# A change to a kernel

A Trainium2 kernel in Tile for eight cores. Each change is traced through the code before it is run; then its result is given, and at the end why.

## The inputs

From the reference program:

~~~python
kernel_name = 'mk_vit_tower_postln_d1_tok_img768_r4_138674'
~~~

The reference program's inputs, by name, type and shape, before any split over the cores:

~~~text
x: bfloat16 [8, 3, 512, 192]
L0_tok_freq_bands: bfloat16 [6]
L0_tok_W: bfloat16 [192, 6912]
L0_attn_w_qkv: bfloat16 [576, 192]
L0_attn_b_qkv: bfloat16 [576]
L0_attn_w_proj: bfloat16 [192, 192]
L0_attn_b_proj: bfloat16 [192]
L0_ffn_gate_w: bfloat16 [8, 192]
L0_ffn_w13: bfloat16 [8, 1024, 192]
L0_ffn_w2: bfloat16 [8, 192, 512]
L0_ffn_norm_w: bfloat16 [8, 192]
~~~

## The kernel

This version passes the check below.

~~~python
import numpy as np
import concourse.bass as bass
from concourse import mybir
from concourse.kernels.custom_comms.mesh import tile_mesh_allgather_device
dt = mybir.dt
A = mybir.AluOpType
AF = mybir.ActivationFunctionType
AX = mybir.AxisListType
ET = mybir.EngineType
BF, F16, F32, I32 = dt.bfloat16, dt.float16, dt.float32, dt.int32
R8 = ("core_a", "core_b", "hbm")
ALL = [list(range(8))]
CAP = 1280.0
SLOTS = 64
SINSCALE = 6.2831845 / 65536.0
def input_shard_spec():
    return {
        "x": (R8, None, None, None),
        "L0_tok_W": (R8, None),
        "L0_ffn_w13": (R8, None, None),
        "L0_ffn_w2": (R8, None, None),
        "L0_ffn_norm_w": (R8, None),
    }
def kernel(tc, ins, outs):
    nc = tc.nc
    V, S, G, T, Y = nc.vector, nc.scalar, nc.gpsimd, nc.tensor, nc.sync
    out = outs[0]
    with tc.sbuf_pool(name="cst", bufs=1) as cst, tc.sbuf_pool(name="wk", bufs=2) as wk, \
            tc.psum_pool(name="big", bufs=2) as pbig, tc.psum_pool(name="sm", bufs=4) as psm:
        def C(shape, d, name):
            return cst.tile(shape, d, name=name)
        def W(shape, d, name, bufs=2):
            return wk.tile(shape, d, name=name, bufs=bufs)
        def SM(shape, d):
            return psm.tile(shape, d, name="sm")
        def BIG(shape=(128, 2, 512), d=F32):
            return pbig.tile(list(shape), d, name="big")
        x_s = C([128, 4, 576], BF, "x_s")
        xv = ins["x"][:, :, :, :].flatten().rearrange("(p t c) -> p t c", t=4, p=128)
        fqb = C([128, 6], BF, "fqb")
        w_s = C([96, 1536], BF, "w_s")
        w_r = C([24, 768], BF, "w_r")
        for j in range(4):
            (Y if j % 2 == 0 else S).dma_start(out=w_s[24 * j:24 * j + 24, :], in_=ins["L0_tok_W"][:, 1536 * j:1536 * j + 1536])
        S.dma_start(out=w_r[:], in_=ins["L0_tok_W"][:, 6144:6912])
        Y.dma_start(out=x_s[:, 0:2, :], in_=xv[:, 0:2, :])
        S.dma_start(out=fqb[:], in_=ins["L0_tok_freq_bands"][:].partition_broadcast(128))
        Y.dma_start(out=x_s[:, 2:4, :], in_=xv[:, 2:4, :])
        wq_s = C([96, 6, 192], BF, "wq_s")
        Y.dma_start(out=wq_s[:], in_=ins["L0_attn_w_qkv"][:, :].rearrange("(j p) c -> p j c", p=96))
        wp_s = C([96, 2, 192], BF, "wp_s")
        Y.dma_start(out=wp_s[:], in_=ins["L0_attn_w_proj"][:, :].rearrange("(j p) c -> p j c", p=96))
        idf = C([128, 128], F32, "idf")
        G.memset(idf[:], 0.0)
        G.affine_select(out=idf[:], in_=idf[:], compare_op=A.not_equal, fill=1.0, base=0, pattern=[[-1, 128]], channel_multiplier=1)
        idb = C([128, 128], BF, "idb")
        G.tensor_copy(idb[:], idf[:])
        off = C([128, 1], F32, "off")
        G.memset(off[0:64, :], 0.0)
        G.memset(off[64:128, :], 16384.0)
        qwa = C([128, 36, 32], BF, "qwa")
        qwb = C([65, 36, 32], BF, "qwb")
        hTa = C([128, 512], F16, "hTa")
        hTb = C([65, 512], F16, "hTb")
        oTa = C([128, 512], F16, "oTa")
        oTb = C([65, 512], F16, "oTb")
        fq = C([128, 6], F32, "fq")
        xT = C([128, 5, 512], BF, "xT")
        wv = w_s[:].rearrange("o (d k) -> o k d", k=12)
        wr = w_r[:].rearrange("o (d k) -> o k d", k=12)
        qkT = C([128, 2, 3, 512], F16, "qkT")
        Vt = C([128, 4, 12, 17], F16, "Vt")
        h32 = C([128, 4, 192], F32, "h32")
        wpa = C([128, 192], BF, "wpa")
        wpb = C([65, 192], BF, "wpb")
        PCS = [[0], [1, 2], [3, 4, 5]]
        mine = [C([128, 216 * len(p)], BF, f"wmine{k}") for k, p in enumerate(PCS)]
        ev = [C([128, 8, 216 * len(p)], BF, f"WT{k}") for k, p in enumerate(PCS)]
        WT = [e[:].rearrange("p r (j o) -> p r j o", o=24) for e in ev]
        WI = {i: (k, q) for k, p in enumerate(PCS) for q, i in enumerate(p)}
        dum = C([1, 1], F32, "dum")
        G.memset(dum[:], 0.0)
        deferred = []
        def x_transposes(hf):
            hs = slice(256 * hf, 256 * hf + 256)
            pa = BIG([128, 4, 256], BF)
            pb = SM([128, 256], BF)
            for tt in range(2):
                t = 2 * hf + tt
                c = slice(128 * tt, 128 * tt + 128)
                for d in range(4):
                    T.transpose(pa[:, d, c], x_s[:, t, 128 * d:128 * d + 128], idb[:])
                for s in range(2):
                    T.transpose(pb[64 * s:64 * s + 64, c], x_s[:, t, 512:576], idb[:])
            if hf == 0:
                S.copy(xT[:, 0:2, hs], pa[:, 0:2, :])
                V.tensor_copy(xT[:, 2:4, hs], pa[:, 2:4, :])
                V.tensor_copy(xT[:, 4, hs], pb[:])
            else:
                deferred.append(lambda: (V.tensor_copy(xT[:, 0:4, hs], pa[:]), V.tensor_copy(xT[:, 4, hs], pb[:])))
        def w_piece(pc):
            ps = SM([128, 9 * len(PCS[pc]), 24], BF)
            for q, i in enumerate(PCS[pc]):
                for s in range(2):
                    T.transpose(ps[:, 9 * q + 4 * s:9 * q + 4 * s + 4, :].rearrange("p j o -> p (j o)"), wv[:, 6 * s + i, :], idb[0:96, 0:96])
            for q, i in enumerate(PCS[pc]):
                for s in range(2):
                    T.transpose(ps[64 * s:64 * s + 64, 9 * q + 8, :], wr[:, 6 * s + i, :], idb[0:24, 0:24])
            if pc == 2:
                return lambda: V.tensor_copy(mine[pc][:], ps[:].rearrange("p j o -> p (j o)"))
            S.copy(mine[pc][:], ps[:].rearrange("p j o -> p (j o)"))
        def phase(hf, i, pool):
            hs = slice(256 * hf, 256 * hf + 256)
            ph = W([128, 9, 256], I32, "ph", 3)
            V.tensor_scalar(ph[:, 0:4, :], xT[:, 0:4, hs], fq[:, i:i + 1], None, A.mult)
            if not pool:
                V.tensor_scalar(ph[:, 4:8, :], xT[:, 0:4, hs], fq[:, i:i + 1], 16384.0, A.mult, A.add)
                V.tensor_scalar(ph[:, 8, :], xT[:, 4, hs], fq[:, i:i + 1], off[:, 0:1], A.mult, A.add)
            else:
                V.tensor_scalar(ph[:, 4:6, :], xT[:, 0:2, hs], fq[:, i:i + 1], 16384.0, A.mult, A.add)
                G.tensor_scalar(ph[:, 6:8, :], xT[:, 2:4, hs], fq[:, i:i + 1], 16384.0, A.mult, A.add)
                G.tensor_scalar(ph[:, 8, :], xT[:, 4, hs], fq[:, i:i + 1], off[:, 0:1], A.mult, A.add)
            return ph
        sins = []
        def sin(c, ph):
            ft = W([128, 9, 256], F16, "ft", 4)
            lo = ph[:].rearrange("p a b -> p (a b)").bitcast(dt.int16).rearrange("p (a b t) -> p a b t", t=2, b=256)[:, :, :, 0]
            if c == 0:
                parts = [(slice(0, 4), slice(0, 256)), (slice(4, 9), slice(0, 256))]
            elif c == 11:
                parts = [(slice(0, 9), slice(0, 128)), (slice(0, 9), slice(128, 256))]
            else:
                parts = [(slice(0, 9), slice(0, 256))]
            for a, b in parts:
                sins.append(S.activation(ft[:, a, b], lo[:, a, b], AF.Sin, scale=SINSCALE).ins)
            return ft
        def tok_mm(acc, i, ft):
            for tt in range(2):
                for j in range(9):
                    T.matmul(acc[:, tt, :], lhsT=ft[:, j, 128 * tt:128 * tt + 128], rhs=WT[WI[i][0]][:, :, 9 * WI[i][1] + j, :],
                             start=(i == 0 and j == 0 and tt == 0), stop=(i == 5 and j == 8), skip_group_check=True)
        def h_evac(hf, acc):
            h16 = W([128, 2, 192], F16, "h16")
            if hf == 0:
                V.tensor_copy(h16[:], acc[:])
            else:
                for tt in range(2):
                    V.tensor_copy(h16[:, tt, :], acc[:, tt, :])
            return h16
        def h_tr(hf, h16):
            hs = slice(256 * hf, 256 * hf + 256)
            ph = SM([128, 2, 256], F16)
            for tt in range(2):
                T.transpose(ph[:, 0, 128 * tt:128 * tt + 128], h16[:, tt, 0:128], idh[:])
                T.transpose(ph[0:64, 1, 128 * tt:128 * tt + 128], h16[:, tt, 128:192], idh[:])
            return lambda: (V.tensor_copy(hTa[:, hs], ph[:, 0, :]), V.tensor_copy(hTb[0:64, hs], ph[0:64, 1, :]))
        def qkv_qk(hf):
            hs = slice(256 * hf, 256 * hf + 256)
            for qd in range(3):
                ps = SM([128, 2, 256], F32)
                for w in range(2):
                    hsl = slice(12 * w + 4 * qd, 12 * w + 4 * qd + 4)
                    T.matmul(ps[:, w, :], lhsT=qwa[:, hsl, :].rearrange("p a b -> p (a b)"), rhs=hTa[:, hs], start=True, stop=False)
                    T.matmul(ps[:, w, :], lhsT=qwb[:, hsl, :].rearrange("p a b -> p (a b)"), rhs=hTb[:, hs], start=False, stop=True)
                V.tensor_copy(qkT[:, :, qd, hs], ps[:])
        def qkv_v(hf, acc):
            for tt in range(2):
                t = 2 * hf + tt
                ts = slice(128 * t, 128 * t + 128)
                ps = SM([128, 12, 17], F32)
                T.matmul(ps[:], lhsT=hTa[:, ts], rhs=qwa[:, 24:36, 0:17], start=True, stop=False)
                T.matmul(ps[:], lhsT=hTb[:, ts], rhs=qwb[:, 24:36, 0:17], start=False, stop=True)
                V.tensor_copy(Vt[:, t, :, :], ps[:])
            V.tensor_copy(h32[:, 2 * hf:2 * hf + 2, :], acc[:])
        def prep_attn():
            pa = SM([128, 36, 16], BF)
            pb = SM([64, 36, 16], BF)
            for j in range(6):
                T.transpose(pa[:, 6 * j:6 * j + 6, :].rearrange("p a b -> p (a b)"), wq_s[:, j, 0:128], idb[0:96, 0:96])
                T.transpose(pb[:, 6 * j:6 * j + 6, :].rearrange("p a b -> p (a b)"), wq_s[:, j, 128:192], idb[0:96, 0:96])
            return lambda: (V.tensor_copy(qwa[:, :, 0:16], pa[:]), V.tensor_copy(qwb[0:64, :, 0:16], pb[:]))
        def prep_proj():
            pa = SM([128, 192], BF)
            pb = SM([64, 192], BF)
            for j in range(2):
                T.transpose(pa[:, 96 * j:96 * j + 96], wp_s[:, j, 0:128], idb[0:96, 0:96])
                T.transpose(pb[:, 96 * j:96 * j + 96], wp_s[:, j, 128:192], idb[0:96, 0:96])
            return lambda: (V.tensor_copy(wpa[:], pa[:]), V.tensor_copy(wpb[0:64, :], pb[:]))
        exps = []
        groups = [(a, kp, hp) for a in range(2) for kp in range(2) for hp in range(6)]
        Sq, Pq, O = [], [], []
        def attn_s(a, kp, hp):
            qs = slice(256 * a, 256 * a + 256)
            Sx = BIG([128, 2, 2, 256])
            for kk in range(2):
                kt = 2 * kp + kk
                for j in range(2):
                    h = 2 * hp + j
                    p0 = 32 * (h % 4)
                    T.matmul(Sx[:, j, kk, :], lhsT=qkT[p0:p0 + 32, 1, h // 4, 128 * kt:128 * kt + 128],
                             rhs=qkT[p0:p0 + 32, 0, h // 4, qs], start=True, stop=True, tile_position=(p0, 0))
            return Sx
        def attn_e(Sx):
            P = W([128, 2, 2, 256], BF, "P", 4)
            with tc.issue_after(sins[-1]):
                exps.append(S.activation(P[:].rearrange("p a b c -> p (a b c)"), Sx[:].rearrange("p a b c -> p (a b c)"), AF.Exp, scale=0.25).ins)
            return P
        def attn_pv(a, kp, hp, P, O):
            for kk in range(2):
                kt = 2 * kp + kk
                for j in range(2):
                    h = 2 * hp + j
                    for qt in range(2):
                        T.matmul(O[:, qt, h, :], lhsT=P[:, j, kk, 128 * qt:128 * qt + 128], rhs=Vt[:, kt, h, 0:17],
                                 start=(kp == 0 and kk == 0 and h == 0 and qt == 0), stop=(kp == 1 and kk == 1), skip_group_check=True)
        chunks = [(0, 0), (0, 1), (1, 0), (1, 1)] + [(hf, i) for hf in range(2) for i in range(2, 6)]
        idh = C([128, 128], F16, "idh")
        G.tensor_copy(idh[:], idf[:])
        G.memset(hTb[64:65, :], 1.0)
        G.memset(oTb[64:65, :], 1.0)
        G.memset(qwa[:], 0.0)
        G.memset(qwb[:], 0.0)
        G.memset(qwb[64:65, 12:36, 16:17], 1.0)
        with tc.manual_schedule(engines={ET.PE, ET.DVE, ET.Activation, ET.Pool}):
            S.activation(dum[:], dum[:], AF.Sin)
            wrm = C([128, 512], BF, "wrm")
            V.memset(wrm[:], 0.0)
            pw0 = BIG()
            for k in range(7):
                T.matmul(pw0[:, k % 2, :], lhsT=wrm[:, 0:128], rhs=wrm[:], start=True, stop=True)
            V.tensor_scalar(fq[:], fqb[:], 65536.0, None, A.mult)
            w_piece(0)
            x_transposes(0)
            w_piece(1)
            wp2 = w_piece(2)
            phs = {0: phase(0, 0, False)}
            x_transposes(1)
            fts = {0: sin(0, phs[0])}
            phs[1] = phase(*chunks[1], False)
            wp2()
            deferred.pop()()
            accs = [SM([128, 2, 192], F32), SM([128, 2, 192], F32)]
            dl_ = {}
            def tok_step(c):
                hf, i = chunks[c]
                if c + 1 < 12:
                    fts[c + 1] = sin(c + 1, phs[c + 1])
                if c + 2 < 12:
                    phs[c + 2] = phase(*chunks[c + 2], c + 2 >= 5)
                if c == 4:
                    dl_["pw"]()
                if c == 8:
                    dl_["h16"] = h_evac(0, accs[0])
                if c == 9:
                    dl_["hq"]()
                tok_mm(accs[hf], i, fts[c])
                if c == 3:
                    dl_["pw"] = prep_attn()
                if c == 8:
                    dl_["hq"] = h_tr(0, dl_["h16"])
                if c == 9:
                    qkv_qk(0)
                if c == 10:
                    qkv_v(0, accs[0])
                    O.append(SM([128, 2, 12, 17], F32))
                    for g in range(2):
                        Sq.append(attn_s(*groups[g]))
                if c == 11:
                    for g in range(2):
                        Pq.append(attn_e(Sq[g]))
            with tc.collective(replica_groups=ALL, shared_outs=[e[:] for e in ev], sems=3) as cc:
                def send(k):
                    return cc.remote_dma_broadcast_einops(ev[k][:], mine[k][:], remote_sem=cc.sems[k], repeat="R p f -> S p R f")
                def recv(k, inc):
                    cc.wait_inc(cc.sems[k], inc, acquire=[ev[k][:]])
                i0 = send(0)
                i1 = send(1)
                recv(0, i0)
                recv(1, i1)
                i2 = send(2)
                recv(2, i2)
            Y.dma_start(out=qwb[64:65, :, 0:16], in_=ins["L0_attn_b_qkv"][:].rearrange("(a h d) -> a h d", a=1, d=16))
            Y.dma_start(out=wpb[64:65, :], in_=ins["L0_attn_b_proj"][:].unsqueeze(0))
            for c in range(12):
                tok_step(c)
            for g in range(2, 6):
                if g == 2:
                    h16 = h_evac(1, accs[1])
                Sq.append(attn_s(*groups[g]))
                if g == 2:
                    hq = h_tr(1, h16)
                    hq()
                if g == 3:
                    qkv_qk(1)
                if g == 4:
                    qkv_v(1, accs[1])
                Pq.append(attn_e(Sq[g]))
                attn_pv(*groups[g - 2], Pq[g - 2], O[0])
        g_s = C([8, 192], BF, "g_s")
        Y.dma_start(out=g_s[:], in_=ins["L0_ffn_gate_w"][:, :])
        w13_s = C([128, 8, 192], BF, "w13_s")
        ld = Y.dma_start(out=w13_s[:], in_=ins["L0_ffn_w13"][:, :, :].flatten().rearrange("(m p c) -> p m c", m=8, p=128))
        tc.add_manual_dep(ld.ins, sins[6].name, mybir.DependencyInfo(mybir.DependencyClass.Sync, mybir.DependencyReason.DATA), reason="after the W exchange")
        w2_s = C([96, 2, 512], BF, "w2_s")
        Y.dma_start(out=w2_s[:], in_=ins["L0_ffn_w2"][:, :, :].flatten().rearrange("(j p h) -> p j h", p=96, h=512))
        nwa = C([128, 1], BF, "nwa")
        nwb = C([128, 1], BF, "nwb")
        nwv = ins["L0_ffn_norm_w"][:, :].flatten().unsqueeze(1)
        Y.dma_start(out=nwa[:], in_=nwv[0:128, :])
        for k in range(2):
            Y.dma_start(out=nwb[64 * k:64 * k + 64, :], in_=nwv[128:192, :])
        pid = Y.partition_id()
        tab = np.zeros((8, 8, 8), np.float32)
        for r in range(8):
            tab[r, :r, :] = 1.0
        ltab = nc.inline_tensor(tab.reshape(8, 64))
        ltm = C([128, 8, 8], F32, "ltm")
        Y.dma_start(out=ltm[:].rearrange("p r e -> p (r e)"), in_=ltab[bass.ds(pid, 1), :].partition_broadcast(128).rearrange("p a f -> p (a f)"))
        ones = C([128, 128], BF, "ones")
        G.memset(ones[:], 1.0)
        ut = C([128, 128], BF, "ut")
        G.memset(ut[:], 1.0)
        G.affine_select(out=ut[:], in_=ut[:], compare_op=A.is_gt, fill=0.0, base=0, pattern=[[1, 128]], channel_multiplier=-1)
        uti = C([128, 128], BF, "uti")
        G.memset(uti[:], 1.0)
        G.affine_select(out=uti[:], in_=uti[:], compare_op=A.is_ge, fill=0.0, base=0, pattern=[[1, 128]], channel_multiplier=-1)
        iota = C([128, SLOTS], BF, "iota")
        G.iota(iota[:], pattern=[[1, SLOTS]], base=1, channel_multiplier=0, allow_small_or_imprecise_dtypes=True)
        gTa = C([128, 8], F32, "gTa")
        gTb = C([64, 8], F32, "gTb")
        EW = C([128, 8, 2304], F16, "EW")
        def prep_ffn():
            pa = SM([128, 8], BF)
            pb = SM([64, 8], BF)
            T.transpose(pa[:], g_s[:, 0:128], idb[0:8, 0:8])
            T.transpose(pb[:], g_s[:, 128:192], idb[0:8, 0:8])
            V.tensor_copy(gTa[:], pa[:])
            V.tensor_copy(gTb[:], pb[:])
            me = C([128, 2304], F16, "emine")
            ps = SM([128, 8, 128], BF)
            for m in range(8):
                T.transpose(ps[:, m, :], w13_s[:, m, 0:128], idb[:])
            V.tensor_scalar(me[:, 0:1024], ps[:].rearrange("p a b -> p (a b)"), nwa[:, 0:1], None, A.mult)
            ps = SM([128, 4, 128], BF)
            for m in range(8):
                p0 = 64 * (m // 4)
                T.transpose(ps[p0:p0 + 64, m % 4, :], w13_s[:, m, 128:192], idb[:])
            V.tensor_scalar(me[:, 1024:1536], ps[:].rearrange("p a b -> p (a b)"), nwb[:, 0:1], None, A.mult)
            ps = SM([128, 4, 192], BF)
            for k in range(4):
                for j in range(2):
                    T.transpose(ps[:, k, 96 * j:96 * j + 96], w2_s[:, j, 128 * k:128 * k + 128], idb[0:96, 0:96])
            V.tensor_copy(me[:, 1536:2304], ps[:].rearrange("p a b -> p (a b)"))
            tile_mesh_allgather_device(tc, EW[:], me[:], "R p f -> S p R f", replica_groups=ALL)
        def rsqrt(v, n, name):
            ti = W([128, n], I32, name + "_i")
            y = W([128, n], F32, name + "_y")
            q = W([128, n], F32, name + "_q")
            V.tensor_scalar(ti[:], v.bitcast(I32), 1, None, A.logical_shift_right)
            V.tensor_scalar(y[:].bitcast(I32), ti[:], -1.0, 1597463007.0, A.mult, A.add)
            for _ in range(2):
                V.scalar_tensor_tensor(q[:], y[:], -0.5, y[:], A.mult, A.mult)
                V.tensor_tensor(q[:], q[:], v, A.mult)
                V.scalar_tensor_tensor(y[:], q[:], 1.5, y[:], A.add, A.mult)
            return y
        x1 = C([128, 4, 192], F32, "x1")
        lg = C([128, 4, 8], F32, "lg")
        wgt = C([128, 4, 8], F32, "wgt")
        msk = C([128, 4, 10], BF, "msk")
        G.memset(msk[:], 0.0)
        z = C([128, 4, 256], F16, "z")
        Pm = W([128, 2, 8, 2 * SLOTS], F16, "ft", 4)
        zg = W([128, 2, 2, 8, 2 * SLOTS], F16, "ph", 3)
        def post_half(a, O):
            qs = slice(256 * a, 256 * a + 256)
            tl = slice(2 * a, 2 * a + 2)
            o16 = W([128, 2, 12, 16], F16, "o16")
            rec = W([128, 2, 12], F32, "rec")
            zs = W([128, 2, 12], F32, "zsum")
            V.tensor_copy(zs[:], O[:, :, :, 16])
            V.reciprocal(rec[:], zs[:])
            V.tensor_tensor(o16[:], O[:, :, :, 0:16], rec[:].unsqueeze(3).to_broadcast([128, 2, 12, 16]), A.mult)
            po = SM([128, 2, 256], F16)
            for qt in range(2):
                ov = o16[:, qt].rearrange("p h d -> p (h d)")
                T.transpose(po[:, 0, 128 * qt:128 * qt + 128], ov[:, 0:128], idh[:])
                T.transpose(po[0:64, 1, 128 * qt:128 * qt + 128], ov[:, 128:192], idh[:])
            V.tensor_copy(oTa[:, qs], po[:, 0, :])
            V.tensor_copy(oTb[0:64, qs], po[0:64, 1, :])
            yv = W([128, 2, 192], F32, "yv")
            st = W([128, 2, 6], F32, "st")
            mv = W([128, 2, 2], F32, "mv")
            ps = SM([128, 2, 192], F32)
            for qt in range(2):
                ts = slice(256 * a + 128 * qt, 256 * a + 128 * qt + 128)
                T.matmul(ps[:, qt, :], lhsT=oTa[:, ts], rhs=wpa[:], start=(qt == 0), stop=False, skip_group_check=True)
                T.matmul(ps[:, qt, :], lhsT=oTb[:, ts], rhs=wpb[:], start=False, stop=True, skip_group_check=True)
            V.tensor_tensor(yv[:], ps[:], h32[:, tl, :], A.add)
            for qt in range(2):
                V.bn_stats(st[:, qt, :], yv[:, qt, :])
            for qt in range(2):
                V.bn_aggr(mv[:, qt, :], st[:, qt, :])
            ve = W([128, 2, 2], F32, "ve")
            V.tensor_scalar(ve[:, 0, :], mv[:, :, 1], 1e-5, None, A.add)
            V.tensor_scalar(ve[:, 1, :], mv[:, :, 1], 1.0 + 0.25e-6, 0.25e-11, A.mult, A.add)
            rs = rsqrt(ve[:].rearrange("p a b -> p (a b)"), 4, "r1")
            for qt in range(2):
                t = 2 * a + qt
                V.tensor_scalar(x1[:, t, :], yv[:, qt, :], mv[:, qt, 0:1], rs[:, qt:qt + 1], A.subtract, A.mult)
            for qt in range(2):
                t = 2 * a + qt
                G.tensor_scalar(z[:, t, 0:192], yv[:, qt, :], mv[:, qt, 0:1], rs[:, 2 + qt:3 + qt], A.subtract, A.mult)
                G.tensor_copy(z[:, t, 192:256], z[:, t, 128:192])
            pl = SM([128, 2, 8], F32)
            px = SM([128, 2, 2, 128], F32)
            for qt in range(2):
                t = 2 * a + qt
                T.transpose(px[:, qt, 0, :], x1[:, t, 0:128], idf[:])
                T.transpose(px[0:64, qt, 1, :], x1[:, t, 128:192], idf[:])
            xa = W([128, 2, 128], F32, "xa")
            xb = W([64, 2, 128], F32, "xb")
            V.tensor_copy(xa[:], px[:, :, 0, :])
            V.tensor_copy(xb[:], px[0:64, :, 1, :])
            for qt in range(2):
                T.matmul(pl[:, qt, :], lhsT=xa[:, qt, :], rhs=gTa[:], start=(qt == 0), stop=False, skip_group_check=True)
                T.matmul(pl[:, qt, :], lhsT=xb[:, qt, :], rhs=gTb[:], start=False, stop=True, skip_group_check=True)
            V.tensor_copy(lg[:, tl, :], pl[:])
            m8 = W([128, 2, 8], F32, "m8")
            for qt in range(2):
                V.max(out=m8[:, qt, :], in_=lg[:, 2 * a + qt, :])
            V.tensor_tensor(msk[:, tl, 0:8], lg[:, tl, :], m8[:, :, 1:2].to_broadcast([128, 2, 8]), A.is_ge)
            pq = SM([128, 2, 8], F32)
            T.matmul(pq[:], lhsT=uti[:], rhs=msk[:, tl, 0:8], start=True, stop=True)
            sl = W([128, 2, 8], BF, "sl")
            V.tensor_tensor(sl[:], pq[:], msk[:, tl, 0:8], A.mult)
            for qt in range(2):
                V.tensor_tensor(Pm[:, a, :, SLOTS * qt:SLOTS * qt + SLOTS], iota[:].unsqueeze(1).to_broadcast([128, 8, SLOTS]), sl[:, qt, :].unsqueeze(2).to_broadcast([128, 8, SLOTS]), A.is_equal)
            for qt in range(2):
                t = 2 * a + qt
                for k in range(2):
                    pg = SM([128, 8, SLOTS], F32)
                    T.matmul(pg[:], lhsT=z[:, t, 128 * k:128 * k + 128], rhs=Pm[:, a, :, SLOTS * qt:SLOTS * qt + SLOTS], start=True, stop=True)
                    V.tensor_copy(zg[:, a, k, :, SLOTS * qt:SLOTS * qt + SLOTS], pg[:])
            mid = W([128, 2], F32, "mid")
            V.tensor_tensor(mid[:], m8[:, :, 0], m8[:, :, 1], A.add)
            dl = W([128, 2, 8], F32, "dl")
            V.scalar_tensor_tensor(dl[:], lg[:, tl, :], 2.0, mid[:].unsqueeze(2).to_broadcast([128, 2, 8]), A.mult, A.subtract)
            S.activation(dl[:], dl[:], AF.Tanh, scale=0.5)
            V.scalar_tensor_tensor(wgt[:, tl, :], dl[:], 1.0, msk[:, tl, 0:8], A.add, A.mult)
            bz = W([128, 4], F32, "bz")
            zf = zs[:].rearrange("p a h -> p (a h)")
            V.tensor_reduce(bz[:, 0:1], zf, AX.X, A.max)
            V.tensor_reduce(bz[:, 1:2], zf, AX.X, A.min)
            V.tensor_reduce(bz[:, 2:3], sl[:].rearrange("p a e -> p (a e)"), AX.X, A.max)
            V.tensor_scalar(bz[:, 0:1], bz[:, 0:1], 1e30, None, A.is_lt)
            V.tensor_scalar(bz[:, 1:2], bz[:, 1:2], 1e-30, None, A.is_gt)
            V.tensor_scalar(bz[:, 2:3], bz[:, 2:3], float(SLOTS) + 0.5, None, A.is_lt)
            V.tensor_tensor(bz[:, 0:1], bz[:, 0:1], bz[:, 1:2], A.mult)
            V.tensor_tensor(msk[:, 2 * a, 8:9], bz[:, 0:1], bz[:, 2:3], A.mult)
        cw = C([128, 4, 8], F32, "cw")
        sc1 = C([128, 4], F32, "sc1")
        allc = C([128, 8, 10], F32, "allc")
        Pw = W([128, 2, 8, 2 * SLOTS], F16, "ft", 4)
        def route():
            pc = SM([128, 10], F32)
            for t in range(4):
                T.matmul(pc[:], lhsT=ones[:], rhs=msk[:, t, :], start=(t == 0), stop=(t == 3))
            cnt = C([128, 10], F32, "cnt")
            V.tensor_copy(cnt[:], pc[:])
            tile_mesh_allgather_device(tc, allc[:], cnt[:], "R p f -> S p R f", replica_groups=ALL)
            pp = SM([128, 8], F32)
            for t in range(4):
                T.matmul(pp[:], lhsT=ut[:], rhs=msk[:, t, 0:8], start=(t == 0), stop=(t == 3))
            pos = C([128, 4, 8], F32, "pos")
            V.tensor_copy(pos[:, 0, :], pp[:])
            for t in range(3):
                V.tensor_tensor(pos[:, t + 1, :], pos[:, t, :], msk[:, t, 0:8], A.add)
            bs = C([128, 8, 8], F32, "bs")
            V.tensor_tensor(bs[:], allc[:, :, 0:8], ltm[:], A.mult)
            base = C([128, 8], F32, "base")
            V.tensor_reduce(base[:], bs[:].rearrange("p r e -> p e r"), AX.X, A.add)
            V.tensor_scalar(base[:], base[:], -1.0, CAP, A.mult, A.add)
            V.tensor_tensor(pos[:], pos[:], base[:].unsqueeze(1).to_broadcast([128, 4, 8]), A.is_lt)
            V.scalar_tensor_tensor(cw[:], pos[:], 0.5, wgt[:], A.mult, A.mult)
            V.tensor_reduce(sc1[:], cw[:], AX.X, A.add)
            V.tensor_scalar(sc1[:], sc1[:], 1.0, None, A.add)
            cwb = C([128, 4, 8], F16, "cwb")
            V.tensor_copy(cwb[:], cw[:])
            for t in range(4):
                c = slice(SLOTS * (t % 2), SLOTS * (t % 2) + SLOTS)
                V.tensor_tensor(Pw[:, t // 2, :, c], Pm[:, t // 2, :, c], cwb[:, t, :].unsqueeze(2).to_broadcast([128, 8, SLOTS]), A.mult)
        ys = W([128, 2, 8, 192], F16, "wsag", 1)
        def moe(a, after):
            for e in range(8):
                wa = EW[:, e, 0:1024].rearrange("p (m h) -> p m h", h=128)
                wb = EW[:, e, 1024:1536].rearrange("p (m h) -> p m h", h=128)
                w2 = EW[:, e, 1536:2304].rearrange("p (k d) -> p k d", d=192)
                gu = BIG([128, 2, 4, 128])
                for j in range(4):
                    for w in range(2):
                        T.matmul(gu[:, w, j, :], lhsT=wa[:, 4 * w + j, :], rhs=zg[:, a, 0, e, :], start=(j == 0), stop=False, skip_group_check=True)
                for j in range(4):
                    for w in range(2):
                        T.matmul(gu[:, w, j, :], lhsT=wb[64 * w:64 * w + 64, j, :], rhs=zg[64 * w:64 * w + 64, a, 1, e, :], start=False, stop=True, skip_group_check=True)
                sg = W([128, 4, 128], F16, "sg", 3)
                with tc.issue_after(after):
                    S.activation(sg[:], gu[:, 0], AF.Silu)
                hid = W([128, 4, 128], F16, "hid", 3)
                V.tensor_tensor(hid[:], gu[:, 1], sg[:], A.mult)
                py = SM([128, 192], F32)
                for k in range(4):
                    T.matmul(py[:], lhsT=hid[:, k, :], rhs=w2[:, k, :], start=(k == 0), stop=(k == 3))
                S.copy(ys[:, a, e, :], py[:])
        yo = C([128, 4, 192], F32, "yo")
        def final(a):
            tl = slice(2 * a, 2 * a + 2)
            pt = SM([128, 8, 128], F16)
            for e in range(8):
                T.transpose(pt[:, e, :], Pw[:, a, e, :], idh[:])
            PT = W([128, 8, 128], F16, "PT")
            V.tensor_copy(PT[:], pt[:])
            acc = BIG()
            for e in range(8):
                for tt in range(2):
                    T.matmul(acc[:, tt, 0:192], lhsT=PT[64 * tt:64 * tt + 64, e, :], rhs=ys[64 * tt:64 * tt + 64, a, e, :],
                             start=(e == 0), stop=(e == 7), skip_group_check=True)
            st = W([128, 2, 6], F32, "fst")
            mv = W([128, 2, 2], F32, "fmv")
            for tt in range(2):
                t = 2 * a + tt
                V.scalar_tensor_tensor(yo[:, t, :], x1[:, t, :], sc1[:, t:t + 1], acc[:, tt, 0:192], A.mult, A.add)
                V.bn_stats(st[:, tt, :], yo[:, t, :])
            for tt in range(2):
                V.bn_aggr(mv[:, tt, :], st[:, tt, :])
            ve = W([128, 2], F32, "fve")
            V.tensor_scalar(ve[:], mv[:, :, 1], 1e-5, None, A.add)
            rs = rsqrt(ve[:], 2, "rf")
            ob = W([128, 384], BF, "ob")
            for tt in range(2):
                t = 2 * a + tt
                V.tensor_scalar(ob[:, 192 * tt:192 * tt + 192], yo[:, t, :], mv[:, tt, 0:1], rs[:, tt:tt + 1], A.subtract, A.mult)
            ag = W([128, 8, 384], BF, "ph", 3)
            tile_mesh_allgather_device(tc, ag[:], ob[:], "R p f -> S p R f", replica_groups=ALL)
            ov = out[:, :, :].rearrange("r (p t) c -> p r (t c)", t=4)
            Y.dma_start(out=ov[:, :, 384 * a:384 * a + 384], in_=ag[:])
        O.append(SM([128, 2, 12, 17], F32))
        for g in range(6, 24):
            Sq.append(attn_s(*groups[g]))
            attn_pv(*groups[g - 2], Pq[g - 2], O[groups[g - 2][0]])
            Pq.append(attn_e(Sq[g]))
            if g == 6:
                prep_ffn()
            if g == 7:
                prep_proj()()
        for g in (22, 23):
            attn_pv(*groups[g], Pq[g], O[1])
        post_half(0, O[0])
        post_half(1, O[1])
        route()
        moe(0, exps[-1])
        final(0)
        moe(1, exps[-1])
        final(1)
~~~

## The check

Each version is built for the chip and then run in the instruction-level simulator with its race detector on. The run must end, and the outputs must be finite and agree with the reference within bounds. A version can fail by a data race, a semaphore race, a deadlock, NaN or inf, wrong values, a read of memory that it has not written, or a refusal by the build. The simulator fills memory that was never written with NaN and refuses most reads of bytes that still belong to an earlier tile. Tile gives a tile its slot at its first write; tiles of one tag take their slots in the order in which the code first writes them, while other ready work may be reordered; a deadlock over slots is found when the kernel is built.

## Change 1, to the kernel above

~~~diff
--- before.py
+++ after.py
@@ -201,19 +201,22 @@
                              rhs=qkT[p0:p0 + 32, 0, h // 4, qs], start=True, stop=True, tile_position=(p0, 0))
             return Sx
         def attn_e(Sx):
-            P = W([128, 2, 2, 256], BF, "P", 4)
+            P = W([128, 2, 2, 256], BF, "P", 6)
             with tc.issue_after(sins[-1]):
                 exps.append(S.activation(P[:].rearrange("p a b c -> p (a b c)"), Sx[:].rearrange("p a b c -> p (a b c)"), AF.Exp, scale=0.25).ins)
             return P
-        def attn_pv(a, kp, hp, P, O):
+        def new_o():
+            return SM([128, 2, 256], F32), SM([128, 256], F32)
+        def attn_pv(g):
+            a, kp, hp = groups[g]
+            qd = hp // 2
             for kk in range(2):
                 kt = 2 * kp + kk
-                for j in range(2):
-                    h = 2 * hp + j
-                    for qt in range(2):
-                        T.matmul(O[:, qt, h, :], lhsT=P[:, j, kk, 128 * qt:128 * qt + 128], rhs=Vt[:, kt, h, 0:17],
-                                 start=(kp == 0 and kk == 0 and h == 0 and qt == 0), stop=(kp == 1 and kk == 1), skip_group_check=True)
-        chunks = [(0, 0), (0, 1), (1, 0), (1, 1)] + [(hf, i) for hf in range(2) for i in range(2, 6)]
+                for j in range(4):
+                    o = O[a][0][32 * j:32 * j + 17, qd, :] if qd < 2 else O[a][1][32 * j:32 * j + 17, :]
+                    T.matmul(o, lhsT=Vt[:, kt, 4 * qd + j, :], rhs=Pq[g + j // 2][:, j % 2, kk, :],
+                             start=(kp == 0 and kk == 0 and qd != 1), stop=(kp == 1 and kk == 1), skip_group_check=True, tile_position=(0, 32 * j))
+        chunks = [(hf, i) for hf in range(2) for i in range(6)]
         idh = C([128, 128], F16, "idh")
         G.tensor_copy(idh[:], idf[:])
         G.memset(hTb[64:65, :], 1.0)
@@ -247,22 +250,21 @@
                     fts[c + 1] = sin(c + 1, phs[c + 1])
                 if c + 2 < 12:
                     phs[c + 2] = phase(*chunks[c + 2], c + 2 >= 5)
-                if c == 4:
+                if c == 2:
                     dl_["pw"]()
+                if c == 7:
+                    dl_["h16"] = h_evac(0, accs[0])
                 if c == 8:
-                    dl_["h16"] = h_evac(0, accs[0])
-                if c == 9:
                     dl_["hq"]()
                 tok_mm(accs[hf], i, fts[c])
-                if c == 3:
+                if c == 0:
                     dl_["pw"] = prep_attn()
+                if c == 7:
+                    dl_["hq"] = h_tr(0, dl_["h16"])
                 if c == 8:
-                    dl_["hq"] = h_tr(0, dl_["h16"])
+                    qkv_qk(0)
                 if c == 9:
-                    qkv_qk(0)
-                if c == 10:
                     qkv_v(0, accs[0])
-                    O.append(SM([128, 2, 12, 17], F32))
                     for g in range(2):
                         Sq.append(attn_s(*groups[g]))
                 if c == 11:
@@ -283,6 +285,7 @@
             Y.dma_start(out=wpb[64:65, :], in_=ins["L0_attn_b_proj"][:].unsqueeze(0))
             for c in range(12):
                 tok_step(c)
+            O.append(new_o())
             for g in range(2, 6):
                 if g == 2:
                     h16 = h_evac(1, accs[1])
@@ -295,7 +298,8 @@
                 if g == 4:
                     qkv_v(1, accs[1])
                 Pq.append(attn_e(Sq[g]))
-                attn_pv(*groups[g - 2], Pq[g - 2], O[0])
+                if g % 2 == 1:
+                    attn_pv(g - 3)
         g_s = C([8, 192], BF, "g_s")
         Y.dma_start(out=g_s[:], in_=ins["L0_ffn_gate_w"][:, :])
         w13_s = C([128, 8, 192], BF, "w13_s")
@@ -377,9 +381,16 @@
             o16 = W([128, 2, 12, 16], F16, "o16")
             rec = W([128, 2, 12], F32, "rec")
             zs = W([128, 2, 12], F32, "zsum")
-            V.tensor_copy(zs[:], O[:, :, :, 16])
+            oU = W([128, 3, 256], F16, "oU")
+            V.tensor_copy(oU[:, 0:2, :], O[0][:])
+            V.tensor_copy(oU[:, 2, :], O[1][:])
+            pt = SM([128, 2, 12, 32], F16)
+            for qt in range(2):
+                for qd in range(3):
+                    T.transpose(pt[:, qt, 4 * qd:4 * qd + 4, :].rearrange("p h d -> p (h d)"), oU[:, qd, 128 * qt:128 * qt + 128], idh[:])
+            V.tensor_copy(zs[:], pt[:, :, :, 16])
             V.reciprocal(rec[:], zs[:])
-            V.tensor_tensor(o16[:], O[:, :, :, 0:16], rec[:].unsqueeze(3).to_broadcast([128, 2, 12, 16]), A.mult)
+            V.tensor_tensor(o16[:], pt[:, :, :, 0:16], rec[:].unsqueeze(3).to_broadcast([128, 2, 12, 16]), A.mult)
             po = SM([128, 2, 256], F16)
             for qt in range(2):
                 ov = o16[:, qt].rearrange("p h d -> p (h d)")
@@ -448,15 +459,16 @@
             S.activation(dl[:], dl[:], AF.Tanh, scale=0.5)
             V.scalar_tensor_tensor(wgt[:, tl, :], dl[:], 1.0, msk[:, tl, 0:8], A.add, A.mult)
             bz = W([128, 4], F32, "bz")
-            zf = zs[:].rearrange("p a h -> p (a h)")
-            V.tensor_reduce(bz[:, 0:1], zf, AX.X, A.max)
-            V.tensor_reduce(bz[:, 1:2], zf, AX.X, A.min)
-            V.tensor_reduce(bz[:, 2:3], sl[:].rearrange("p a e -> p (a e)"), AX.X, A.max)
-            V.tensor_scalar(bz[:, 0:1], bz[:, 0:1], 1e30, None, A.is_lt)
-            V.tensor_scalar(bz[:, 1:2], bz[:, 1:2], 1e-30, None, A.is_gt)
-            V.tensor_scalar(bz[:, 2:3], bz[:, 2:3], float(SLOTS) + 0.5, None, A.is_lt)
-            V.tensor_tensor(bz[:, 0:1], bz[:, 0:1], bz[:, 1:2], A.mult)
-            V.tensor_tensor(msk[:, 2 * a, 8:9], bz[:, 0:1], bz[:, 2:3], A.mult)
+            V.tensor_reduce(bz[:, 0:1], oU[:].rearrange("p a b -> p (a b)"), AX.X, A.max)
+            V.tensor_reduce(bz[:, 1:2], oU[:].rearrange("p a b -> p (a b)"), AX.X, A.min)
+            V.tensor_reduce(bz[:, 2:3], zs[:].rearrange("p a h -> p (a h)"), AX.X, A.min)
+            V.tensor_reduce(bz[:, 3:4], sl[:].rearrange("p a e -> p (a e)"), AX.X, A.max)
+            V.tensor_scalar(bz[:, 0:1], bz[:, 0:1], 6e4, None, A.is_lt)
+            V.tensor_scalar(bz[:, 1:2], bz[:, 1:2], -6e4, None, A.is_gt)
+            V.tensor_scalar(bz[:, 2:3], bz[:, 2:3], 0.0625, None, A.is_gt)
+            V.tensor_scalar(bz[:, 3:4], bz[:, 3:4], float(SLOTS) + 0.5, None, A.is_lt)
+            V.tensor_tensor(bz[:, 0:2], bz[:, 0:2], bz[:, 2:4], A.mult)
+            V.tensor_tensor(msk[:, 2 * a, 8:9], bz[:, 0:1], bz[:, 1:2], A.mult)
         cw = C([128, 4, 8], F32, "cw")
         sc1 = C([128, 4], F32, "sc1")
         allc = C([128, 8, 10], F32, "allc")
@@ -543,17 +555,18 @@
             tile_mesh_allgather_device(tc, ag[:], ob[:], "R p f -> S p R f", replica_groups=ALL)
             ov = out[:, :, :].rearrange("r (p t) c -> p r (t c)", t=4)
             Y.dma_start(out=ov[:, :, 384 * a:384 * a + 384], in_=ag[:])
-        O.append(SM([128, 2, 12, 17], F32))
         for g in range(6, 24):
             Sq.append(attn_s(*groups[g]))
-            attn_pv(*groups[g - 2], Pq[g - 2], O[groups[g - 2][0]])
+            if g == 14:
+                O.append(new_o())
+            if g % 2 == 0:
+                attn_pv(g - 2)
             Pq.append(attn_e(Sq[g]))
             if g == 6:
                 prep_ffn()
             if g == 7:
                 prep_proj()()
-        for g in (22, 23):
-            attn_pv(*groups[g], Pq[g], O[1])
+        attn_pv(22)
         post_half(0, O[0])
         post_half(1, O[1])
         route()
~~~

### Trace

1. The diff, hunk by hunk.
 - `attn_e`: tag `P` goes from 4 to 6 bufs.
 - `new_o` makes two `sm` PSUM tiles, `[128, 2, 256]` and `[128, 256]` F32. `attn_pv(g)` swaps operands: V is stationary, P is moving, and the output is `O[a][0][32*j:32*j+17, qd, :]` or `O[a][1][32*j:32*j+17, :]`.
 - `chunks` becomes all of half 0, then all of half 1.
 - `tok_step`: the indices of `pw`, `h16`, `hq`, `qkv_qk` and `qkv_v` move earlier, and the O allocation leaves.
 - First S loop: O is made before it; PV runs at odd g with `g - 3`.
 - `post_half`: new `oU` (F16, SBUF), six transposes into `pt` (tag `sm`), and `zs` and `o16` read `pt`.
 - `bz`: the reductions read `oU`, `zs` and `sl`.
 - Last loop: O[1] is made at g = 14, PV runs at even g with `g - 2`, then `attn_pv(22)`.

2. Space for `P` and `oU`. `P` is 2*2*256*2 = 2048 B, so two more bufs add 4096; `oU` is 3*256*2 = 1536 B, twice, 3072.
 Summing the printed `cst` tiles padded to 32 B gives about 121,072 B (EW 36,864, ev 20,736, qkT 6144, xT 5120, x_s and emine 4608 each, and the rest).
 The `wk` tags give about 91,328 B (ph 27,648, ft 18,432, P 12,288, wsag 6144, PT 4096, oU 3072 and so on).
 The total is 212,400 B. The Trainium skill's SBUF page gives about 208 KiB usable. It fits by 592 B if the allgather helper takes no SBUF of its own, which is not printed.

3. Chunk order. c = 0..5 are (0,0)..(0,5), c = 6..11 are (1,0)..(1,5). `tok_mm` starts at i = 0 and ends at i = 5, so `accs[0]` is complete after c = 5 and `h_evac(0)` at c = 7 reads a finished sum. Does `phase` for c = 6 find its x? `deferred.pop()()` runs before the loop, so `xT` half 1 is written. WT piece 2 is now wanted at c = 3 rather than 5; the wait goes with the `ev[2]` acquire and only costs time.
 `dl_["pw"]()` at c = 2 follows `prep_attn` at c = 0, and `qkv_qk(0)` at c = 8 follows both that and `hq` at c = 8. Closed by order.

4. Slots of `sm` (4). Could an order of first writes lock up?
 - c = 0..2: `accs[0]`, pa, pb. Three.
 - c = 7: `accs[0]`, `accs[1]`, the `h_tr` tile; at c = 8 `hq()` empties it before `qkv_qk(0)` cycles its tiles. `accs[0]` is last read at c = 9.
 - g = 3: `accs[1]`, O[0][0], two free. `qkv_v(1)` at g = 4 releases `accs[1]`.
 - g = 6: `attn_pv(4)` has hp = 4, qd = 2, and first writes O[0][1]. `prep_ffn` then takes pa and pb: four in all. g = 7: `prep_proj` two likewise, after those are evacuated.
 - g = 14: `attn_pv(12)` writes O[1][0]; g = 18: `attn_pv(16)` writes O[1][1]. All four are then O tiles, with no other `sm` writer before `post_half(0)`, whose first PSUM reads are the `oU` copies that free O[0]. `pt` follows those copies, then `po` after `o16`. No cycle.

5. P readiness. `attn_pv(g)` uses `Pq[g]` and `Pq[g+1]`. At g = 3 it takes Pq[0] and Pq[1]; at g = 6, Pq[4] and Pq[5]; at the end, Pq[22] and Pq[23]. Each is appended before. Six bufs cover the lag. Heads: qd = hp//2, j = 0..3 gives h = 4qd + j, with `j // 2` choosing the pair and `j % 2` the head within it. Correct.

6. Accumulation flags. O[a][0] is 2*256*4 = 2048 B, one bank. For qd = 0, kp = 0, kk = 0, each j starts in its own quadrant, at columns 0..255. qd = 1 has no start: its columns' bits were cleared by qd = 0's start, so its first matmul overwrites and the second adds. The Trainium skill's PSUM page says that start clears the whole bank over the written quadrants, so this is the first idiom it names. qd = 2 starts in its own bank. Does a later qd = 0 trip at kp = 1 start again? `kp == 0` is false. The sums hold.

7. Which rows does PV write? `lhsT=Vt[:, kt, 4 * qd + j, :]` has 17 columns (`Vt` is `[128, 4, 12, 17]`), so M = 17. For j = 0 the output is partitions 0..16, for j = 1 32..48, for j = 2 64..80, for j = 3 96..112. Partitions 17..31, 49..63, 81..95 and 113..127 receive nothing: 60 of 128 rows. The same PSUM page says that on the inactive partitions of a written quadrant the data stay untouched although the bit is set.

8. Who reads those rows? `V.tensor_copy(oU[:, 0:2, :], O[0][:])` and `V.tensor_copy(oU[:, 2, :], O[1][:])` read all 128 partitions. Is there a memset of the O tiles, or another writer? `new_o` only calls `SM`, and no line other than `attn_pv` writes these tiles. Does `Vt` have padding to 32 columns? `qkv_v` uses `0:17` and the shape is 17. So the copy reads 60 rows that O never wrote.

9. What lies there? O[0][0] takes a recycled `sm` slot: by g = 3 the four slots have already served w_piece, x_transposes, accs and the qkv tiles, several of which covered 128 partitions. So the rows hold an earlier tile's bytes (or, beyond what it covered, the NaN fill). The later lines do discard columns 17..31 of `pt` (`16` and `0:16` are all they read), but the copy comes before that and takes the full range. The `bz` reductions over `oU` also take those rows in, though column 8 of `msk` reaches only `cnt` and `allc`, of which just `0:8` is used.

10. The remaining operands. `pt` is 2*12*32*2 = 1536 B, one bank; the F16 transposes use F16 `idh`. `o16` has one PSUM input and `rec` in SBUF. `bz[:, 0:2]` times `bz[:, 2:4]` has equal shapes. All legal.

11. Weighing. The slot order, flags and P indices hold, and the SBUF total is tight but fits on the printed tiles. The certain fault, on every schedule, is the first `oU` copy in `post_half(0)`: it reads partitions 17..31 of every quadrant, never written under that tile and still carrying earlier tiles' bytes. It comes before any transposed NaN could show in an output. A refusal for space is a lesser possibility. The forecast is a failing read of unwritten memory.

Verdict before the run: it reads memory that it has not written, or goes out of bounds (chance of passing: 6 in 100).

### Result

The version read memory that it had not written, or went out of bounds.

~~~text
concourse.bass_interp.WorkerFailure: Worker process crashed during simulation: 1 (exit code 1), 2 (exit code 1), 3 (exit code 1), 4 (exit code 1), 5 (exit code 1), 6 (exit code 1), 7 (exit code 1), 8 (exit code 1)
Worker 1 raised RuntimeError: Attempt to read data for psum tensor sm_613 (id: 21) accessed memory that's potentially conflicting with
- sm_637 (line 35, id: 26)
(The other workers' errors are in this exception's `raised`, and on stderr.)
~~~

## Trying a fix

Steps 7 to 9 found this fault: `sm_613` is likely `O[0][0]`, read by the first `oU` copy, and `sm_637` (line 35, id: 26) an earlier user of its slot. All 128 rows need a write, so `new_o` should clear both tiles.

~~~diff
--- before.py
+++ after.py
@@ -207,5 +207,8 @@
             return P
         def new_o():
-            return SM([128, 2, 256], F32), SM([128, 256], F32)
+            o01, o2 = SM([128, 2, 256], F32), SM([128, 256], F32)
+            V.memset(o01[:], 0.0)
+            V.memset(o2[:], 0.0)
+            return o01, o2
         def attn_pv(g):
             a, kp, hp = groups[g]
~~~

Both memsets write every row before PV, and `start` still makes the first sums overwrite. Each `O[a][1]` now takes its slot at `new_o`: with `accs[1]` live, one of four `sm` slots remains for the half 1 tiles, each emptied by Vector in code order. At g = 14 all four are O tiles, with no other `sm` writer until `post_half(0)`. SBUF is unchanged. Wrong values hidden behind the first fault are the main remaining risk. Chance of passing: 85 in 100.

The patched version passed the check.

The run confirms that clearing both tiles in `new_o` ends the refusal and leaves the sums right; the patched version was not run on a chip. It cures the fault. That `sm_613` is `O[0][0]` stays an inference. Given up: PV waits for a memset, and the O tiles hold their `sm` slots from `new_o` instead of from their first PV. Zeroing `oU` and copying only the written rows would be another place, untested.

## Why change 1 failed

The deciding rule is the check's: most reads of bytes that still belong to an earlier tile are refused, this Vector copy's among them, even where later lines drop the values. Before the change the PV output put queries on all 128 partitions and wrote all 17 columns of every head, so each O tile was complete when `post_half` read it.

Chip: unclear. Later lines keep only columns `0:16` and `16` of `pt`, and the `bz` reductions feed only column 8 of `msk`, which reaches no output. But the Trainium skill's TensorE page describes a transpose as a matmul with identity, so whether a stale inf in `oU` could spread to kept values is open.

The trace in hindsight. The forecast was right. Steps 7 and 8 decided it: M = 17, 60 unwritten rows, and a copy of the full range.

Step 2 is slightly out: "The total is 212,400 B" and "fits by 592 B". Recounted with 32 B padding, `cst` is 121,088 and `wk` 91,328, so 212,416 with about 400 spare. The helper's own SBUF rested on lines left out; the failing version reached simulation, so the space doubt is settled, and the patched version adds no SBUF.

The slot order of step 4 built, and it also built in the patched version, where both O tiles take their slots at `new_o`. Step 9 left open a tile's bytes or NaN fill; the message names another tile. The pass bears out steps 5 and 6 on the heads and the flags, and no second fault showed.

To carry over. When a matmul's operands are swapped so that its output covers only part of each 32-partition quadrant, compare the partitions it writes with those that every later read takes. The rest hold an earlier tile's bytes, most reads of which the check refuses, or the NaN fill.
